# A change to a kernel

A Trainium2 kernel in raw Bass. Each change is traced through the code before it is run; then its result is given, and at the end why.

## The inputs

From the reference program:

~~~python
kernel_name = 'mk_adaln_attn_ffn_d1_seqx_r8_1b65b6'
~~~

The reference program's inputs, by name, type and shape:

~~~text
x: float32 [4, 256, 128]
cond_1024: float32 [4, 128]
L0_cond_w_q: float32 [128, 128]
L0_cond_b_q: float32 [128]
L0_cond_w_k: float32 [128, 128]
L0_cond_b_k: float32 [128]
L0_cond_w_v: float32 [128, 128]
L0_cond_b_v: float32 [128]
L0_cond_w_o: float32 [128, 128]
L0_cond_b_o: float32 [128]
L0_cond_w_f1: float32 [128, 512]
L0_cond_b_f1: float32 [512]
L0_cond_w_f2: float32 [512, 128]
L0_cond_b_f2: float32 [128]
L0_cond_w_ada: float32 [128, 768]
L0_cond_b_ada: float32 [768]
L0_attn_W_dq: float32 [128, 32]
L0_attn_W_uq: float32 [32, 128]
L0_attn_W_dkv: float32 [128, 32]
L0_attn_W_uk: float32 [32, 128]
L0_attn_W_uv: float32 [32, 128]
L0_attn_W_o: float32 [128, 128]
L0_cond2_Wx: float32 [128, 512]
L0_cond2_Wh: float32 [128, 512]
L0_cond2_b: float32 [512]
L0_ffn_w1: float32 [128, 512]
L0_ffn_b1: float32 [512]
L0_ffn_w2: float32 [512, 128]
L0_ffn_b2: float32 [128]
~~~

## The kernel

This version passes the check below. Parts that the changes do not touch are left out, as marked.

~~~python
import math
from contextlib import ExitStack
import concourse.bass as bass
from concourse import mybir
ALU = mybir.AluOpType
ACT = mybir.ActivationFunctionType
AX = mybir.AxisListType
F32 = mybir.dt.float32
F16 = mybir.dt.float16
BF16 = mybir.dt.bfloat16
B, S, D, H = 4, 256, 128, 16
HD = D // H
FF = 512
P = 128
HALVES = S // P
TILES = B * HALVES
GROUP = 4
NG = H // GROUP
FC = FF // P
# ... lines 20 to 34 left out
SLOTS = 4
(X_SQ, ARG, IS_SMALL, LN_MINUS, LN_PLUS, N_SQ, ALPHA, V_FACTOR, NORM_SQ, U_NORM,
 XY, TANH_N, Y_FACTOR, Y_SQ, X_WEIGHT, U_WEIGHT, DENOM, F1_FACTOR, ROOT, NEWTON, GUARDED) = range(21)
# ... lines 38 to 45 stand in the diff
BIAS_ROWS = BF16_PARTS * 4
def adaln_attention_lstm_ffn(nc, x, cond, w_q, b_q, w_k, b_k, w_v, b_v, w_o, b_o, w_f1, b_f1, w_f2, b_f2,
                             w_ada, b_ada, W_dq, W_uq, W_dkv, W_uk, W_uv, W_o, Wx, Wh, b_g, w1, b1, w2, b2, out):
    with ExitStack() as ctx:
        def sb(name, shape, dt=F32):
            return ctx.enter_context(nc.sbuf_tensor(name, shape, dt))
        def ps(name, shape, dt=F32):
            return ctx.enter_context(nc.psum_tensor(name, shape, dt))
        def sem(name):
            return ctx.enter_context(nc.semaphore(name))
        ident = sb("ident", [P, P])
        identb = sb("identb", [P, P], BF16)
        identh = sb("identh", [P, P], F16)
        mask = sb("mask", [P, GROUP, P], BF16)
# ... lines 60 to 72 left out
        wf2 = sb("wf2", [P, FC, D])
# ... lines 74 to 76 left out
        w_mla = sb("w_mla", [P, 3, D])
        wo_m = sb("wo_m", [P, D])
        wx = sb("wx", [P, 4, D])
# ... lines 80 to 89 stand in the diff
        b2s = sb("b2s", [1, D])
        x_tb = sb("x_tb", [P, CHUNKS, D])
        x_tm = sb("x_tm", [P, TILES, D])
# ... lines 93 to 102 left out
        qz = sb("qz", [P, H, B * S])
        pairs = qz[:].rearrange("p h n -> p (h n)").bitcast(F16)
        kS, qS = (pairs[:, i * NG * B * S:(i + 1) * NG * B * S].rearrange("p (g n) -> p g n", g=NG) for i in range(2))
        k_pair, q_pair = (pairs[:, i * TILES * H * SLOTS * HD:(i + 1) * TILES * H * SLOTS * HD].rearrange(
            "p (t h s d) -> p (t h) s d", t=TILES, s=SLOTS, d=HD) for i in range(2, 4))
        q_slab = pairs[:, H * B * S:].rearrange("p (h n) -> p h n", h=H)
        vaug = sb("vaug", [P, TILES, H, VP])
        hn = sb("hn", [P, 3, TILES, H])
        p_mla = sb("p_mla", [P, 2, 512])
        p_cond = [a[:].rearrange("p a t h d -> p a (t h d)")[:, i, :] for a in (q_sq, q_tm) for i in range(3)]
        oTs = sb("oTs", [P, 2, S])
        rd = sb("rd", [P, 2, HALVES, GROUP])
        rdm = sb("rdm", [P, 2, GROUP])
# ... lines 116 to 121 left out
        mx = sb("mx", [P, 2, GROUP])
        pt_mla = q_sq[:].rearrange("p a t h d -> p (a t h d)")[:, 1024:2048].rearrange("p (a n) -> p a n", a=2)
        q_tm_flat = q_tm[:].rearrange("p a t h d -> p (a t h d)")
# ... lines 125 to 136 stand in the diff
        o_sb = tb[:, 0:2, :]
        xT = x1_tm[:].rearrange("p t n -> p (t n)")
        oT = qT[:].rearrange("p t n -> p (t n)")
        bank = ps("bank", [P, 8, 512])
# ... lines 141 to 211 left out
        mx_ready = sem("mx_ready")
        mp_ready = sem("mp_ready")
        mt_mm = sem("mt_mm")
        mt_ready = sem("mt_ready")
        mpv_mm = sem("mpv_mm")
        mo_copied = sem("mo_copied")
        mo_turned = sem("mo_turned")
        mo_normed = sem("mo_normed")
        moT_mm = sem("moT_mm")
        moT_ready = sem("moT_ready")
# ... lines 222 to 225 left out
        wox_mm = sem("wox_mm")
        wox_ready = sem("wox_ready")
        x_turned = sem("x_turned")
# ... lines 229 to 241 stand in the diff
        y_ready = sem("y_ready")
        stored = [sem("stored_even"), sem("stored_odd")]
        block = ctx.enter_context(nc.Block())
        qk_f = q_tm[:].rearrange("p a t h d -> p (a t h) d")
        def doubled(a):
            return a.unsqueeze(2).to_broadcast([P, TILES * H, 2, HD])
        x_tiles = x.rearrange("b (h p) d -> p (b h) d", p=P)
        x_steps = x.rearrange("b (c t) d -> b t c d", t=STEPS)
        out_steps = out.rearrange("b (c t) d -> c t b d", t=STEPS)
# ... lines 251 to 259 left out
        UNITS += [(1, g, b, i) for g in range(NG) for b in range(B) for i in range(2)]
        GROUPS = [(half, g, b) for half in range(HALVES) for g in range(NG) for b in range(B)]
# ... lines 262 to 272 stand in the diff
        LAST = len(PIECES) - 1
# ... lines 274 to 279 stand in the diff
            return g if g < FIRST_UNITS else FIRST_UNITS + 2 * (g - FIRST_UNITS) + 1
        def blocks(m):
            half, g, b, i = UNITS[m]
            if half == 0:
                return [(GROUP * g + j, j, 0) for j in range(GROUP)]
            return [(GROUP * g + 2 * i + j, 2 * i + j, kc) for j in range(2) for kc in range(2)]
# ... lines 286 to 288 left out
        def _(sp):
# ... lines 290 to 310 left out
            for w_s, w_d in ((wx, Wx), (wh, Wh)):
                src = w_d.rearrange("k (g n) -> k g n", g=4)
                sp.dma_start(w_s[:, 0, :], src[:, 2, :]).then_inc(ld_rnn, 16)
                sp.dma_start(w_s[:, 1:3, :], src[:, 0:2, :]).then_inc(ld_rnn, 16)
                sp.dma_start(w_s[:, 3, :], src[:, 3, :]).then_inc(ld_rnn, 16)
# ... lines 316 to 319 left out
            sp.dma_start(w1s[:], w1).then_inc(ld_rnn, 16)
            sp.dma_start(b1s[:], column(b1, FC), allow_slow_non_contiguous=True).then_inc(ld_rnn, 16)
            sp.dma_start(w2s[:], w2.rearrange("(c p) d -> p c d", p=P)).then_inc(ld_rnn, 16)
            sp.dma_start(b2s[:], row(b2)).then_inc(ld_rnn, 16)
            for bb in range(B):
                sp.dma_start(x_tb[bb:P:B, :, :], x_steps[bb]).then_inc(ld_xtb, 16)
            sp.wait_ge(zeros, 2)
            for g in range(NG):
                sp.wait_ge(qT_ready, g + 1)
                for j in range(GROUP):
                    rows = slice(SLOTS * HD * j, SLOTS * HD * (j + 1))
                    sp.dma_start(q_slab[rows, GROUP * g + j, :], qS[rows, g, :]).then_inc(slab_group[g], 16)
            sp.wait_ge(bias_part, 2 * BF16_PARTS - 1)
            sp.dma_start(bg_rows[:], bg_parts).then_inc(bias_ready, 16)
            sp.wait_ge(zeros, 3)
            sp.wait_ge(mq_ready, 2)
            for h in range(H):
                sp.dma_start(qz[h * HD:(h + 1) * HD, h, :], flat(qT[h * HD:(h + 1) * HD])).then_inc(qz_group[h // GROUP], 16)
            for p, (c, a, z) in enumerate(PIECES):
                sp.wait_ge(y_ready, p + 1)
                sp.dma_start(out_steps[c, a // B:z // B], o_sb[a:z, c % 2, :]).then_inc(stored[c % 2], 16)
# ... lines 341 to 343 left out
        def _(pool):
            nc.gpsimd.memset(ident[:], 0.0).then_inc(consts, 1)
            nc.gpsimd.memset(mask[:], 0.0).then_inc(consts, 1)
            nc.gpsimd.memset(gate_cols[:], 0.0).then_inc(consts, 1)
            nc.gpsimd.memset(ones[:], 1.0).then_inc(consts, 1)
            pool.wait_ge(consts, 4)
            nc.gpsimd.affine_select(out=ident[:], in_=ident[:], compare_op=ALU.not_equal, fill=1.0, base=0,
                                    pattern=[[-1, P]], channel_multiplier=1).then_inc(consts, 1)
            nc.gpsimd.affine_select(out=mask[:], in_=mask[:], compare_op=ALU.is_ge, fill=MASKED, base=0,
                                    pattern=[[0, GROUP], [-1, P]], channel_multiplier=1).then_inc(consts, 1)
            pool.wait_ge(consts, 5)
            nc.gpsimd.tensor_copy(identb[:], ident[:]).then_inc(consts, 1)
            nc.gpsimd.tensor_copy(identh[:], ident[:]).then_inc(consts, 1)
            nc.gpsimd.memset(vaug[:], 0.0).then_inc(vaug_zero, 1)
            pool.wait_ge(vaug_zero, 1)
            nc.gpsimd.memset(vaug[:, :, :, HD:HD + 1], HEADS_UP).then_inc(zeros, 1)
            for h in range(H):
# ... lines 361 to 367 stand in the diff
            nc.gpsimd.memset(qz[:], 0.0).then_inc(zeros, 1)
            pool.wait_ge(pv_mm, B * NG)
            nc.gpsimd.memset(vaug[:, :, :, HD:HD + 1], 1.0).then_inc(zeros, 1)
            pool.wait_ge(w_ready, 4)
            bias = bg[:].rearrange("a g n -> a (g n)")
            for i in range(BF16_PARTS):
                part = bg_parts[:, 4 * i:4 * i + 4, :].rearrange("a g n -> a (g n)")
                nc.gpsimd.tensor_copy(part, bias).then_inc(bias_part, 1)
                pool.wait_ge(bias_part, 2 * i + 1)
# ... lines 377 to 383 stand in the diff
            act.dma_start(x_tm[:], x_tiles).then_inc(ld_x, 16)
            taken = [0, 0, 0]
            def col(k):
                return small[:, k, :]
            def root(a, y):
# ... lines 389 to 393 left out
                nc.scalar.activation(y, y, ACT.Exp, scale=-0.5).then_inc(roots_out, 1)
            def squared(src):
                for k in range(2):
                    taken[2] += 1
                    act.wait_ge(sq_in, taken[2])
                    ts = slice(TILES // 2 * k, TILES // 2 * (k + 1))
                    nc.scalar.activation(flat(tb[:, ts]), flat(src[:, ts]), ACT.Square).then_inc(sq_out, 1)
            def front_roots(k):
                root(col(ARG), col(ROOT))
                act.wait_ge(ratio_ready, k)
                nc.scalar.activation(col(LN_PLUS), col(ARG), ACT.Ln, bias=1.0)
                nc.scalar.activation(col(LN_MINUS), col(ARG), ACT.Ln, bias=1.0, scale=-1.0).then_inc(ln_ready, 1)
                root(col(ARG), col(ROOT))
            def join_roots(k):
# ... lines 408 to 413 left out
                nc.scalar.activation(col(TANH_N), col(U_NORM), ACT.Tanh).then_inc(tanh_out, 1)
            nc.scalar.preload_act_table_set(LN_EXP)
            for k, (a, z) in enumerate(ADA_PARTS):
                n = z - a
                for i in range(B * n // 512):
                    act.wait_ge(ada_mm, B // 2 * k + i + 1)
                    per = 512 // n
# ... lines 421 to 439 left out
            for g in range(NG):
                act.wait_ge(q_turned, g + 1)
                nc.scalar.activation(qS[:, g, :], bank[:, NG + g, :].bitcast(F16), ACT.Copy).then_inc(qT_ready, 1)
            for w in range(2 * B * NG):
# ... lines 444 to 447 left out
                nc.scalar.activation(p_cond[w % 6], bank[:, 2 * pair:2 * pair + 2, :].rearrange("p k n -> p (k n)"),
                                     ACT.Exp, scale=SCALE / QK_SCALE ** 2).then_inc(exp_done, 1)
# ... lines 450 to 459 left out
            for w in (wx, bg):
                for g0, g1, f in ((0, 3, .5), (3, 4, 1.)):
                    nc.scalar.mul(w[:, g0:g1, :], w[:, g0:g1, :], A_SCALE * f).then_inc(w_ready, 1)
            for g0, g1, f in ((0, 3, .5), (3, 4, 1.)):
# ... lines 464 to 469 stand in the diff
            squared(v_tm)
            root(col(GUARDED), col(V_FACTOR))
# ... lines 472 to 482 left out
            nc.scalar.activation(wox[:].rearrange("p g n -> p (g n)"), bank[:, 5, :], ACT.Copy).then_inc(wox_ready, 1)
# ... lines 484 to 486 left out
            for k in range(2):
                act.wait_ge(mq_mm, k + 1)
                nc.scalar.mul(flat(qT[:, 4 * k:4 * k + 4, :]), bank[:, 2 + k, :], SCALE).then_inc(mq_ready, 1)
# ... lines 490 to 504 stand in the diff
                    act.wait_ge(mpv_mm, m - 1)
                nc.scalar.activation(pt_mla[:, m % 2, :], bank[:, 2 + m % 2, :], ACT.Copy).then_inc(mt_ready, 1)
            for m in range(FIRST_UNITS):
                m_exp(m)
# ... lines 509 to 538 stand in the diff
        @block.vector
        def _(vec):
            counts = {}
            def go(ins, signal=None):
                s = dve if signal is None else signal
                ins.then_inc(s, 1)
                counts[id(s)] = counts.get(id(s), 0) + 1
                return s
            def done(s=dve):
                vec.wait_ge(s, counts[id(s)])
            def step(ins, signal=None):
                done(go(ins, signal))
            V = nc.vector
            def wide(a):
                return a.unsqueeze(2).to_broadcast([P, TILES, D])
            def statistics(src):
                for t in range(TILES):
                    go(V.bn_stats(st6[:, t, :], src[:, t, :]))
                done()
                for t in range(TILES):
                    go(V.bn_aggr(mv[:, t, :], st6[:, t, :]))
                done()
# ... lines 561 to 563 left out
            step(V.tensor_scalar(ada_b[:, D:2 * D], ada_b[:, D:2 * D], 1.0, None, ALU.add))
# ... lines 565 to 665 left out
            for t in range(TILES):
                vec.wait_ge(qkv_mm, t + 1)
                V.scalar_tensor_tensor(q_tm[:, :, t].rearrange("p a h d -> p a (h d)"),
                                       bank[:, 2 + t % 4, 0:3 * D].rearrange("p (a n) -> p a n", a=3), small[:, V_FACTOR, t:t + 1],
                                       bqkv[:], ALU.mult, ALU.add).then_inc(qkv_ready, 1)
# ... lines 671 to 685 left out
            for a in (0, 1):
                V.scalar_tensor_tensor(q_f[:, a * n:a * n + n, :], q_f[:, a * n:a * n + n, :], QK_SCALE,
                                       hn_g[:, a * n:a * n + n].unsqueeze(2).to_broadcast([P, n, HD]), ALU.mult, ALU.mult).then_inc(qk_scaled, 1)
            vec.wait_ge(zeros, 1)
            V.tensor_tensor(vaug[:].rearrange("p t h v -> p (t h) v")[:, :, 0:HD], q_f[:, 2 * n:3 * n, :],
                            hn_g[:, 2 * n:3 * n].unsqueeze(2).to_broadcast([P, TILES * H, HD]), ALU.mult).then_inc(vaug_ready, 1)
            vec.wait_ge(qk_scaled, 2)
            vec.wait_ge(q_high, 1)
            V.tensor_tensor(q_pair[:, :, 2:SLOTS, :], doubled(q_f[:, 0:n, :]), q_pair[:, :, 0:2, :], ALU.subtract).then_inc(q_low, 1)
            vec.wait_ge(k_high, 1)
            V.tensor_tensor(k_pair[:, :, 1:SLOTS:2, :], doubled(q_f[:, n:2 * n, :]), k_pair[:, :, 0:SLOTS:2, :], ALU.subtract).then_inc(k_low, 1)
            for g in range(NG):
                vec.wait_ge(k_turned, g + 1)
                V.tensor_copy(kS[:, g, :], bank[:, g, :].bitcast(F16)).then_inc(kT_ready, 1)
            def o_copy(u):
# ... lines 701 to 703 left out
                V.tensor_copy(oTs[:, u % 2, :], bank[:, 4 + u % 2, 0:S]).then_inc(o_copied, 1)
            def o_norm(u):
                vec.wait_ge(o_turned, u + 1)
                g, bb = divmod(u, B)
                tr = bank[:, 6 + u % 2, 0:S].rearrange("p (h j v) -> p h j v", h=HALVES, j=GROUP)
                step(V.reciprocal(rd[:, u % 2], tr[:, :, :, HD]))
                o4 = o_tm[:].rearrange("p t (g j d) -> p t g j d", g=NG, d=HD)
                V.tensor_tensor(o4[:, HALVES * bb:HALVES * bb + HALVES, g], tr[:, :, :, 0:HD],
                                rd[:, u % 2].unsqueeze(3).to_broadcast([P, HALVES, GROUP, HD]), ALU.mult).then_inc(o_normed, 1)
# ... lines 713 to 733 left out
            for t in range(TILES):
# ... lines 735 to 738 left out
                V.tensor_tensor(f1_tm[t % 2], bank[:, 2 + t % 2, :], bf1_all[:], ALU.add).then_inc(f1_biased, 1)
# ... lines 740 to 747 left out
            for t in range(TILES):
                go(V.scalar_tensor_tensor(ta[:, t, :], bank[:, 6 + t // 4, (t % 4) * P:(t % 4 + 1) * P], small[:, F1_FACTOR, t:t + 1], bf2[:], ALU.mult, ALU.add),
# ... lines 750 to 757 left out
            def m_max(m):
# ... lines 759 to 761 left out
                if m >= 2:
                    vec.wait_ge(mp_ready, m - 1)
                V.tensor_reduce(mx[:, m % 2, 0:512 // n], bank[:, m % 2, :].rearrange("p (j n) -> p j n", n=n), AX.X, ALU.max,
                                negate=True).then_inc(mx_ready, 1)
            def m_weights(m):
# ... lines 767 to 773 stand in the diff
                    vec.wait_ge(mo_turned, g - 1)
                V.tensor_copy(oTs[:, g % 2, 0:P], bank[:, 4, 0:P]).then_inc(mo_copied, 1)
# ... lines 776 to 782 stand in the diff
                                rdm[:, g % 2].unsqueeze(2).to_broadcast([P, GROUP, HD]), ALU.mult).then_inc(mo_normed, 1)
            def m_oT(half):
                vec.wait_ge(moT_mm, half + 1)
                for a, z in ((0, STEPS), (STEPS, P)):
                    V.tensor_copy(oT[:, half * 512 + a * B:half * 512 + z * B].rearrange("p (t b) -> p t b", b=B),
                                  bank[:, 0, :].rearrange("p (b t) -> p t b", b=B)[:, a:z, :]).then_inc(moT_ready, 1)
            m_max(0)
            for m in range(FIRST_UNITS):
                if m + 1 < FIRST_UNITS:
# ... lines 792 to 794 left out
                if m >= 2:
                    m_norm(m - 2)
# ... lines 797 to 803 stand in the diff
                vec.wait_ge(y_mm, p + 1)
# ... lines 805 to 811 stand in the diff
                    yield lambda: m_max(FIRST_UNITS + m)
                if w == 0 and 2 <= m <= SECOND_UNITS + 1:
                    yield lambda: m_weights(FIRST_UNITS + m - 2)
                if w == 1 and m >= 4 and m % 2 == 0 and m <= SECOND_UNITS + 2:
                    yield lambda: m_out(FIRST_UNITS + (m - 4) // 2)
                if w == 1 and m >= 5 and m % 2 == 1 and m <= SECOND_UNITS + 3:
                    yield lambda: m_norm(FIRST_UNITS + (m - 5) // 2)
# ... lines 819 to 839 stand in the diff
        @block.tensor
        def _(pe):
            T = nc.tensor
            pe.wait_ge(consts, 5)
            pe.wait_ge(ld_ada, 48)
            T.transpose(bank[:, 0, 0:B], cond4[:], ident[0:B, 0:B]).then_inc(cond_t, 1)
            pe.wait_ge(cond_ready, 2)
            for k, (a, z) in enumerate(ADA_PARTS):
                per = 512 // (z - a)
                for bb in range(B):
                    y = bank[:, 1 + 2 * k + bb // per, bb % per * (z - a):(bb % per + 1) * (z - a)]
                    T.matmul(y, ones[:], ada_b[:, a:z], start=True, stop=False)
                    ins = T.matmul(y, condR[:, bb], ada_w[:, a:z], start=False, stop=True)
                    if bb % per == per - 1:
                        ins.then_inc(ada_mm, 1)
            def turn8(src, base, signal, ready=None, count=0):
                for k in range(2):
                    if ready is not None:
                        pe.wait_ge(ready, count + k + 1)
                    for t in range(4):
                        ins = T.transpose(bank[:, base + k, t * P:(t + 1) * P], src(4 * k + t), ident[:])
# ... lines 861 to 863 left out
            for t in range(TILES):
# ... lines 865 to 867 left out
                T.matmul(bank[:, 2 + t % 4, 0:3 * D], vT[:, t, :], wqkv[:].rearrange("p a n -> p (a n)"), start=True, stop=True).then_inc(qkv_mm, 1)
# ... lines 869 to 876 left out
            def scores(w):
# ... lines 878 to 881 left out
                if w % (2 * B) == 0:
                    pe.wait_ge(slab_group[g], 16 * GROUP)
# ... lines 884 to 939 left out
            T.transpose(bank[0:64, 4, 0:P], wd[:].rearrange("p a n -> p (a n)"), ident[:]).then_inc(wd_turned, 1)
# ... lines 941 to 946 left out
            def f1_product(t):
                if t >= 2:
                    pe.wait_ge(f1_biased, t - 1)
                T.matmul(bank[:, 2 + t % 2, :], vT[:, t, :], wf1[:], start=True, stop=True).then_inc(f1_mm, 1)
# ... lines 951 to 972 left out
            T.transpose(bank[:, 4, 0:P], wo_m[:], ident[:]).then_inc(wo_turned, 1)
            pe.wait_ge(woT_ready, 1)
            T.matmul(bank[:, 5, :], woT, wx[:].rearrange("p g n -> p (g n)"), start=True, stop=True).then_inc(wox_mm, 1)
            turn8(lambda t: v_tm[:, t, :], 0, co_turned, cond_out)
            pe.wait_ge(w_mla_ready, 2)
            for j, signal in ((0, mq_mm), (1, mk_mm)):
                for k in range(2):
                    pe.wait_ge(co_ready, k + 1)
                    T.matmul(bank[:, 2 + 2 * j + k, :], w_mla[:, j, :], flat(vT[:, 4 * k:4 * k + 4, :]), start=True, stop=True).then_inc(signal, 1)
            for k in range(2):
                for t in range(4):
                    ins = T.matmul(bank[:, 6 + k, t * P:(t + 1) * P], vT[:, 4 * k + t, :], w_mla[:, 2, :], start=True, stop=True)
                ins.then_inc(mv_mm, 1)
            kT_flat = flat(kT[:])
            def m_scores(m, part=None):
                half, g, b, i = UNITS[m]
                n = P * (half + 1)
                per = 512 // n
                if m == FIRST_UNITS and part == 0:
                    pe.wait_ge(moT_ready, 2)
                if part in (None, 0) and m >= 2:
                    pe.wait_ge(mp_ready, m - 1)
                js = range(per) if part is None else [part]
                for j in js:
                    h = GROUP * g + 2 * i + j
                    T.matmul(bank[:, m % 2, j * n:(j + 1) * n], qz[:, h, b * S + half * P:b * S + half * P + P],
                             kT_flat[:, b * S:b * S + n], start=(j == 0), stop=True, skip_group_check=True)
                    if half == 1:
                        ins = T.matmul(bank[:, m % 2, (j + 1) * n - P:(j + 1) * n], identb[:], mask[:, 0, :], start=False, stop=True,
                                       skip_group_check=True)
                if half == 0:
                    ins = T.matmul(bank[:, m % 2, :], identb[:], mask[:], start=False, stop=True, skip_group_check=True)
                if js[-1] == per - 1:
                    ins.then_inc(ms_mm, 1)
            def m_turn(m, blocks=range(4)):
# ... lines 1008 to 1016 stand in the diff
                half, _, b, _ = UNITS[m]
                g = group_of(m)
                if parts[0] == 0:
# ... lines 1020 to 1025 stand in the diff
                                   start=(kc == 0), stop=(kc == half), tile_position=(0, VP * j))
                if parts[-1] == 3:
                    ins.then_inc(mpv_mm, 1)
            def m_back(g):
# ... lines 1030 to 1054 stand in the diff
                for t in range(4):
                    ins = T.transpose(bank[:, k, t * P:(t + 1) * P], x_tb[:, 4 * k + t, :], ident[:])
                ins.then_inc(x_turned, 1)
            pe.wait_ge(mv_ready, 1)
# ... lines 1059 to 1065 stand in the diff
            m_scores(0)
            for m in range(FIRST_UNITS):
                if m + 1 < FIRST_UNITS:
                    if (m + 1) % B == 0:
                        pe.wait_ge(qz_group[(m + 1) // B], 16 * GROUP)
                    m_scores(m + 1)
                if m >= 1:
                    m_values(m - 1)
                m_turn(m)
                if m >= 2:
# ... lines 1076 to 1086 stand in the diff
                    pe.wait_ge(hist_ready, STEPS * c + z // B)
# ... lines 1088 to 1158 stand in the diff
        'L0_cond2_Wx', 'L0_cond2_Wh', 'L0_cond2_b', 'L0_ffn_w1', 'L0_ffn_b1', 'L0_ffn_w2', 'L0_ffn_b2']
def kernel(**inputs):
    import numpy as np
# ... lines 1162 to 1169 left out
    args.append(nc.dram_tensor("out_y", (B, S, D), F32, kind="ExternalOutput").ap())
# ... lines 1171 to 1173 left out
~~~

## The check

Each version is built for the chip and then run in the instruction-level simulator with its race detector on. The run must end, and the outputs must be finite and agree with the reference within bounds. A version can fail by a data race, a semaphore race, a deadlock, NaN or inf, wrong values, a read of memory that it has not written, or a refusal by the build. The simulator fills memory that was never written with NaN and refuses most reads of bytes that still belong to an earlier tile.

## Change 1, to the kernel above

~~~diff
--- before.py
+++ after.py
@@ -38,8 +38,9 @@
 SMALL_COLS = 21
 STEPS = 32
 CHUNKS = S // STEPS
-GW = 4 * B
-H_SCALE = 4096.0
+H_SCALE = 2.0
+ROUNDER = 1.5 * 2.0 ** 13
+SMALLEST = 1e-20
 W_SCALE = 16.0
 A_SCALE = H_SCALE * W_SCALE
 BF16_PARTS = 3
@@ -80,10 +81,11 @@
         wh = sb("wh", [P, 4, D])
         bg = sb("bg", [1, 4, D])
         bg_rows = sb("bg_rows", [BIAS_ROWS, D], BF16)
-        gate_cols = sb("gate_cols", [BIAS_ROWS, STEPS * GW], BF16)
+        gate_cols = sb("gate_cols", [BIAS_ROWS, STEPS, 4, B], BF16)
         wox = sb("wox", [P, 4, D])
         wha = sb("wha", [P, 4, D], F16)
         whb = sb("whb", [P, 4, D], F16)
+        whn = sb("whn", [P, 4, D], F16)
         w1s = sb("w1s", [P, FF])
         b1s = sb("b1s", [P, FC])
         w2s = sb("w2s", [P, FC, D])
@@ -125,12 +127,14 @@
         wdT = q_tm_flat[0:64, 0:P]
         woT = q_tm_flat[:, 0:P]
         bg_parts = p_mla[0:1].rearrange("p a n -> p (a n)").bitcast(BF16)[:, 0:BIAS_ROWS * D].rearrange("p (r n) -> p r n", n=D)
-        gates = sb("gates", [P, 2, 5 * B])
-        so = sb("so", [P, 2, B])
-        pr = sb("pr", [P, 2, 2 * B])
-        th = sb("th", [P, 2, B])
-        ha = sb("ha", [P, 2, B], F16)
-        hb = sb("hb", [P, 2, B], F16)
+        keep = sb("keep", [P, 2, B])
+        emit = sb("emit", [P, 2, B])
+        cell_f = sb("cell_f", [P, 2, B, 4])
+        cell_a = sb("cell_a", [P, 2, B, 4])
+        cell = sb("cell", [P, 2, B, 4])
+        hid_f = sb("hid_f", [P, 2, B, 5])
+        hid_a = sb("hid_a", [P, 2, B, 5])
+        hid = sb("hid", [P, 2, B, 5], F16)
         h0 = sb("h0", [P, B])
         hist = v_tm[:].rearrange("p t n -> p (t n)").rearrange("p (t b) -> p t b", b=B)
         gel = ta[:].rearrange("p (a f) n -> p a f n", a=2)
@@ -229,13 +233,18 @@
         xT_ready = sem("xT_ready")
         w_ready = sem("w_ready")
         h_ready = sem("h_ready")
-        hb_ready = sem("hb_ready")
         hist_ready = sem("hist_ready")
-        gates_mm = sem("gates_mm")
-        gates_act = sem("gates_act")
+        keep_mm = sem("keep_mm")
+        emit_mm = sem("emit_mm")
+        new_mm = sem("new_mm")
+        keep_act = sem("keep_act")
+        emit_act = sem("emit_act")
+        new_act = sem("new_act")
+        kept = sem("kept")
         c_new = sem("c_new")
         th_act = sem("th_act")
-        p_ready = sem("p_ready")
+        sig_ready = sem("sig_ready")
+        inv_ready = sem("inv_ready")
         ff_mm = sem("ff_mm")
         gel_ready = sem("gel_ready")
         y_mm = sem("y_mm")
@@ -262,11 +271,11 @@
         FIRST_UNITS = B * NG
         SECOND_UNITS = 2 * B * NG
         ADA_PARTS = ((0, 2 * D), (2 * D, 6 * D))
-        INPUTS_AT = {STEPS - 4: (0, 3), STEPS - 3: (3, 6), STEPS - 2: (6, 9)}
-        free_steps = [t for t in range(S) if t % STEPS not in INPUTS_AT]
-        slot_of = {t: divmod(i, 3) for i, t in enumerate(free_steps)}
+        INPUT_PARTS = 11
+        INPUTS_FROM = 17
+        slot_of = {t: divmod(t, 3) for t in range(3 * (SECOND_UNITS + 4))}
         NO_SLOT = (S, 0)
-        TAIL_FROM = free_steps[3 * (SECOND_UNITS + 3) + 2]
+        TAIL_FROM = 3 * (SECOND_UNITS + 3) + 2
         FFN_FROM = S // 2
         FFN_EVERY = 16
         PIECES = [(c, 0, P) for c in range(CHUNKS - 1)] + [(CHUNKS - 1, 0, P - VP), (CHUNKS - 1, P - VP, P)]
@@ -274,6 +283,26 @@
         FFN_STEPS = [FFN_FROM + FFN_EVERY * c for c in range(CHUNKS - 1)] + [S - VP // B]
         ffn_of = {t0 + i: (p, i) for p, t0 in enumerate(FFN_STEPS) for i in range(min(FFN_EVERY, S - t0))}
         NO_PIECE = (LAST, S)
+        UP_AT = ({i: range(i, i + 1) for i in range(FC)}, {i: range(2 * i, 2 * i + 2) for i in range(2)})
+        GELU_AT = ({i + 1: range(i, i + 1) for i in range(FC)}, {2: range(FC)})
+        DOWN_AT = ({i + 4: range(i, i + 1) for i in range(FC + 2)}, {2: range(0, 2), 3: range(2, 4), 4: range(4, 6)})
+        RESULT_AT = (11, 7)
+        def squeezed(p):
+            return int(p == LAST - 1)
+        def keep_bank(c):
+            return bank[:, 3 + c // 4, (c % 4) * P:(c % 4 + 1) * P].rearrange("p (t b) -> p t b", b=B)
+        def emit_bank(c):
+            return bank[:, 5 - c // 4 * 4, (c % 4) * P:(c % 4 + 1) * P].rearrange("p (t b) -> p t b", b=B)
+        def new_bank(c):
+            return bank[:, 6 + c // 2 % 2, (c % 2) * 2 * P:(c % 2 + 1) * 2 * P].rearrange("p (t g b) -> p t g b", g=2, b=B)
+        def turn_bank(m):
+            return 2 + m % 2 if m < FIRST_UNITS else 2
+        def back_bank(g):
+            return bank[:, 5, 0:P] if g < FIRST_UNITS else bank[:, 4, P:2 * P]
+        def up_bank(c):
+            return bank[:, c % 2 * 3, :]
+        def down_bank(c):
+            return bank[:, 2, c % 2 * D:(c % 2 + 1) * D]
         def group_of(m):
             return m if m < FIRST_UNITS else FIRST_UNITS + (m - FIRST_UNITS) // 2
         def last_unit(g):
@@ -361,7 +390,8 @@
                 ins = nc.gpsimd.memset(q_slab[:, h, :], 0.0)
             ins.then_inc(zeros, 1)
             for i in range(BF16_PARTS):
-                nc.gpsimd.affine_select(out=gate_cols[:], in_=gate_cols[:], compare_op=ALU.not_equal, fill=1.0, base=-4 * i,
+                cols = gate_cols[:].rearrange("r t g b -> r (t g b)")
+                nc.gpsimd.affine_select(out=cols, in_=cols, compare_op=ALU.not_equal, fill=1.0, base=-4 * i,
                                         pattern=[[0, STEPS], [-1, 4], [0, B]], channel_multiplier=1).then_inc(consts, 1)
                 pool.wait_ge(consts, 9 + i)
             pool.wait_ge(score_mm, 2 * B * NG)
@@ -377,7 +407,7 @@
                 if i < BF16_PARTS - 1:
                     nc.gpsimd.tensor_tensor(bias, bias, part, ALU.subtract).then_inc(bias_part, 1)
                     pool.wait_ge(bias_part, 2 * i + 2)
-            pool.wait_ge(w_ready, 7)
+            pool.wait_ge(w_ready, 8)
             nc.gpsimd.tensor_tensor(whb[:], wh[:], wha[:], ALU.subtract).then_inc(w_ready, 1)
         @block.scalar
         def _(act):
@@ -464,6 +494,7 @@
                 nc.scalar.mul(wh[:, g0:g1, :], wh[:, g0:g1, :], W_SCALE * f).then_inc(w_ready, 1)
             act.wait_ge(w_ready, 6)
             nc.scalar.activation(wha[:].rearrange("p g n -> p (g n)"), wh[:].rearrange("p g n -> p (g n)"), ACT.Copy).then_inc(w_ready, 1)
+            nc.scalar.mul(whn[:].rearrange("p g n -> p (g n)"), wh[:].rearrange("p g n -> p (g n)"), -1.0).then_inc(w_ready, 1)
             nc.scalar.mul(h0[:], condT[:], H_SCALE).then_inc(w_ready, 1)
             nc.scalar.preload_act_table_set(LN_EXP)
             front_roots(2)
@@ -490,15 +521,19 @@
             for k in range(2):
                 act.wait_ge(x_turned, k + 1)
                 nc.scalar.activation(xT[:, 512 * k:512 * k + 512], bank[:, k, :], ACT.Copy).then_inc(xT_ready, 1)
-            def m_exp(m):
-                act.wait_ge(mx_ready, m + 1)
-                if m >= 2:
-                    act.wait_ge(mt_mm, m - 1)
+            def m_exp(m, part=None):
                 n = P * (UNITS[m][0] + 1)
-                for j in range(512 // n):
+                per = 512 // n
+                js = range(per) if part is None else [part]
+                if js[0] == 0:
+                    act.wait_ge(mx_ready, m + 1)
+                    if m >= 2:
+                        act.wait_ge(mt_mm, m - 1)
+                for j in js:
                     ins = nc.scalar.activation(p_mla[:, m % 2, j * n:(j + 1) * n], bank[:, m % 2, j * n:(j + 1) * n],
                                                ACT.Exp, bias=mx[:, m % 2, j:j + 1])
-                ins.then_inc(mp_ready, 1)
+                if js[-1] == per - 1:
+                    ins.then_inc(mp_ready, 1)
             def m_weights(m):
                 act.wait_ge(mt_mm, m + 1)
                 if m >= 2:
@@ -509,30 +544,36 @@
                 if m:
                     m_weights(m - 1)
             m_weights(FIRST_UNITS - 1)
-            def gelu(p):
+            def gelu(p, fs=range(FC)):
                 c, a, z = PIECES[p]
-                act.wait_ge(ff_mm, p + 1)
-                if 2 <= p < LAST:
+                if fs[0] == 0 and 2 <= p < LAST:
                     act.wait_ge(y_mm, p - 1)
-                for f in range(FC):
-                    nc.scalar.activation(gel[:, c % 2, f, a:z], bank[:, c % 2, f * P + a:f * P + z], ACT.Gelu,
-                                         scale=1.0 / H_SCALE, bias=b1s[:, f:f + 1]).then_inc(gel_ready, 1)
+                for f in fs:
+                    act.wait_ge(ff_mm, FC * p + f + 1)
+                    nc.scalar.activation(gel[:, c % 2, f, a:z], up_bank(c)[:, f * P + a:f * P + z], ACT.Gelu,
+                                         scale=-1.0 / H_SCALE, bias=b1s[:, f:f + 1]).then_inc(gel_ready, 1)
             def act_jobs(t):
                 m, w = slot_of.get(t, NO_SLOT)
-                if w == 0 and 1 <= m <= SECOND_UNITS:
-                    yield lambda: m_exp(FIRST_UNITS + m - 1)
+                if w in (0, 1) and 1 <= m <= SECOND_UNITS:
+                    yield lambda: m_exp(FIRST_UNITS + m - 1, w)
                 p, i = ffn_of.get(t, NO_PIECE)
-                if i == 2:
-                    yield lambda: gelu(p)
+                if i in GELU_AT[squeezed(p)]:
+                    yield lambda: gelu(p, GELU_AT[squeezed(p)][i])
             for t in range(S):
                 k = t % 2
-                src = bank[:, 6 + (t // STEPS) % 2, (t % STEPS) * GW:(t % STEPS + 1) * GW]
+                c, i = divmod(t, STEPS)
                 if t == 0:
                     act.wait_ge(c_new, 1)
-                act.wait_ge(gates_mm, t + 1)
-                nc.scalar.activation(gates[:, k, 0:GW], src, ACT.Tanh, scale=1.0 / A_SCALE).then_inc(gates_act, 1)
+                act.wait_ge(keep_mm, t + 1)
+                nc.scalar.activation(keep[:, k, :], keep_bank(c)[:, i], ACT.Tanh, scale=1.0 / A_SCALE).then_inc(keep_act, 1)
+                act.wait_ge(emit_mm, t + 1)
+                nc.scalar.activation(emit[:, k, :], emit_bank(c)[:, i], ACT.Tanh, scale=1.0 / A_SCALE).then_inc(emit_act, 1)
+                act.wait_ge(new_mm, t + 1)
+                nc.scalar.activation(cell_f[:, k, :, 1:3].rearrange("p b s -> p s b"), new_bank(c)[:, i], ACT.Tanh,
+                                     scale=1.0 / A_SCALE).then_inc(new_act, 1)
                 act.wait_ge(c_new, t + 2)
-                nc.scalar.activation(th[:, k, :], gates[:, 1 - k, 4 * B:5 * B], ACT.Tanh, scale=0.5).then_inc(th_act, 1)
+                nc.scalar.activation(hid_a[:, k, :, 0:4:3], cell[:, k, :, 3].unsqueeze(2).to_broadcast([P, B, 2]), ACT.Tanh,
+                                     scale=-1.0).then_inc(th_act, 1)
                 for job in act_jobs(t):
                     job()
             gelu(LAST)
@@ -767,7 +808,7 @@
                 vec.wait_ge(mt_mm, m + 1)
                 if m >= 2:
                     vec.wait_ge(mpv_mm, m - 1)
-                V.tensor_copy(pt_mla[:, m % 2, :], bank[:, 2 + m % 2, :]).then_inc(mt_ready, 1)
+                V.tensor_copy(pt_mla[:, m % 2, :], bank[:, turn_bank(m), :]).then_inc(mt_ready, 1)
             def m_out(g):
                 vec.wait_ge(mpv_mm, last_unit(g) + 1)
                 if g >= 2:
@@ -776,7 +817,7 @@
             def m_norm(g):
                 half, hg, b = GROUPS[g]
                 vec.wait_ge(mo_turned, g + 1)
-                tr = bank[:, 5, 0:P].rearrange("p (j v) -> p j v", j=GROUP)
+                tr = back_bank(g).rearrange("p (j v) -> p j v", j=GROUP)
                 step(V.reciprocal(rdm[:, g % 2], tr[:, :, HD]))
                 o4 = o_tm[:].rearrange("p t (g j d) -> p t g j d", g=NG, d=HD)
                 V.tensor_tensor(o4[:, HALVES * b + half, hg], tr[:, :, 0:HD],
@@ -797,7 +838,15 @@
             m_out(FIRST_UNITS - 1)
             m_norm(FIRST_UNITS - 2)
             m_norm(FIRST_UNITS - 1)
-            step(V.memset(gates[:], 0.0), c_new)
+            for tile in (cell_f, cell_a, cell, hid_f, hid_a):
+                go(V.memset(tile[:], 0.0))
+            done()
+            go(V.memset(cell_f[:, :, :, 3], 0.5))
+            go(V.memset(cell_a[:, :, :, 0:2], 1.0))
+            go(V.memset(hid_f[:, :, :, 2], -1.0))
+            go(V.memset(hid_a[:, :, :, 1:3], ROUNDER))
+            done()
+            step(V.memset(keep[:], 0.0), c_new)
             m_oT(0)
             def result(p):
                 c, a, z = PIECES[p]
@@ -805,7 +854,7 @@
                 vec.wait_ge(ld_xtb, 64)
                 if 2 <= p < LAST:
                     vec.wait_ge(stored[c % 2], 16 * (c // 2))
-                V.tensor_tensor(o_sb[a:z, c % 2, :], bank[a:z, 2 + c % 2, 0:D], x_tb[a:z, c, :], ALU.add).then_inc(y_ready, 1)
+                V.tensor_tensor(o_sb[a:z, c % 2, :], down_bank(c)[a:z], x_tb[a:z, c, :], ALU.add).then_inc(y_ready, 1)
             def vec_jobs(t):
                 m, w = slot_of.get(t, NO_SLOT)
                 if w == 2 and m < SECOND_UNITS:
@@ -819,21 +868,26 @@
                 if t == TAIL_FROM + 1:
                     yield lambda: m_oT(1)
                 p, i = ffn_of.get(t, NO_PIECE)
-                if i == 7:
+                if i == RESULT_AT[squeezed(p)]:
                     yield lambda: result(p)
             for t in range(S):
                 k = t % 2
-                vec.wait_ge(gates_act, t + 1)
-                V.scalar_tensor_tensor(pr[:, k, :], gates[:, k, B:3 * B], 1.0, gates[:, k, 3 * B:5 * B], ALU.add, ALU.mult).then_inc(p_ready, 1)
-                V.tensor_scalar(so[:, k, :], gates[:, k, 0:B], 1.0, 0.5 * H_SCALE, ALU.add, ALU.mult)
-                vec.wait_ge(p_ready, t + 1)
-                V.scalar_tensor_tensor(gates[:, 1 - k, 4 * B:5 * B], pr[:, k, B:2 * B], 0.5, pr[:, k, 0:B], ALU.mult, ALU.add).then_inc(c_new, 1)
+                vec.wait_ge(keep_act, t + 1)
+                V.scalar_tensor_tensor(cell_a[:, k, :, 2], keep[:, k, :], 1.0, cell[:, 1 - k, :, 3], ALU.add, ALU.mult).then_inc(kept, 1)
+                vec.wait_ge(emit_act, t + 1)
+                V.tensor_scalar(hid_f[:, k, :, 1:5:3], emit[:, k, :].unsqueeze(2).to_broadcast([P, B, 2]), 1.0, SMALLEST,
+                                ALU.add, ALU.max).then_inc(sig_ready, 1)
+                vec.wait_ge(new_act, t + 1)
+                vec.wait_ge(kept, t + 1)
+                V.tensor_tensor_scan(cell[:, k].rearrange("p b s -> p (b s)"), cell_f[:, k].rearrange("p b s -> p (b s)"),
+                                     cell_a[:, k].rearrange("p b s -> p (b s)"), 0.0, ALU.mult, ALU.add).then_inc(c_new, 1)
+                vec.wait_ge(sig_ready, t + 1)
+                V.reciprocal(hid_f[:, k, :, 3], hid_f[:, k, :, 1]).then_inc(inv_ready, 1)
                 vec.wait_ge(th_act, t + 1)
-                V.tensor_tensor(ha[:, k, :], so[:, k, :], th[:, k, :], ALU.mult).then_inc(h_ready, 1)
-                hs = hist[:, t, :]
-                V.tensor_tensor(hs, so[:, k, :], th[:, k, :], ALU.mult).then_inc(hist_ready, 1)
-                vec.wait_ge(hist_ready, t + 1)
-                V.tensor_tensor(hb[:, k, :], hs, ha[:, k, :], ALU.subtract).then_inc(hb_ready, 1)
+                vec.wait_ge(inv_ready, t + 1)
+                V.tensor_tensor_scan(hid[:, k].rearrange("p b s -> p (b s)"), hid_f[:, k].rearrange("p b s -> p (b s)"),
+                                     hid_a[:, k].rearrange("p b s -> p (b s)"), 0.0, ALU.mult, ALU.add).then_inc(h_ready, 1)
+                V.tensor_tensor(hist[:, t, :], hid_f[:, k, :, 1], hid_a[:, k, :, 0], ALU.mult).then_inc(hist_ready, 1)
                 for job in vec_jobs(t):
                     job()
             result(LAST)
@@ -1008,9 +1062,9 @@
                 if blocks[0] == 0:
                     pe.wait_ge(mp_ready, m + 1)
                     if m >= 2:
-                        pe.wait_ge(mt_ready, m - 1)
+                        pe.wait_ge(mt_ready, m - 1 if m < FIRST_UNITS else m)
                 for i in blocks:
-                    ins = T.transpose(bank[:, 2 + m % 2, i * P:(i + 1) * P], p_mla[:, m % 2, i * P:(i + 1) * P], ident[:])
+                    ins = T.transpose(bank[:, turn_bank(m), i * P:(i + 1) * P], p_mla[:, m % 2, i * P:(i + 1) * P], ident[:])
                 if blocks[-1] == 3:
                     ins.then_inc(mt_mm, 1)
             def m_values(m, parts=range(4)):
@@ -1020,6 +1074,8 @@
                     pe.wait_ge(mt_ready, m + 1)
                     if g >= 1:
                         pe.wait_ge(mo_copied, g)
+                    if g >= FIRST_UNITS:
+                        pe.wait_ge(mo_normed, g - 1 + (m - FIRST_UNITS) % 2)
                 for i in parts:
                     h, j, kc = blocks(m)[i]
                     ins = T.matmul(bank[VP * j:VP * j + VP, 4, 0:P], vaug[:, HALVES * b + kc, h, :], pt_mla[:, m % 2, i * P:(i + 1) * P],
@@ -1030,25 +1086,33 @@
                 pe.wait_ge(mo_copied, g + 1)
                 if g >= 1:
                     pe.wait_ge(mo_normed, g)
-                T.transpose(bank[:, 5, 0:P], oTs[:, g % 2, 0:P], ident[:]).then_inc(mo_turned, 1)
+                T.transpose(back_bank(g), oTs[:, g % 2, 0:P], ident[:]).then_inc(mo_turned, 1)
             def m_turn_out(half):
                 pe.wait_ge(mo_normed, (half + 1) * FIRST_UNITS)
                 for b in range(B):
                     ins = T.transpose(bank[:, 0, b * P:(b + 1) * P], o_tm[:, HALVES * b + half, :], ident[:])
                 ins.then_inc(moT_mm, 1)
-            def inputs_of(c, parts):
-                acc = bank[:, 6 + c % 2, :]
-                by_gate = acc.rearrange("p (t g b) -> p t g b", g=4, b=B)
-                cols = slice(c * P, (c + 1) * P)
-                for i in parts:
-                    if i == 0:
-                        T.matmul(acc, bg_rows[:], gate_cols[:], start=True, stop=True, skip_group_check=True)
-                    elif i <= 4:
-                        T.matmul(by_gate[:, :, i - 1, :], wx[:, i - 1, :], xT[:, cols], start=False, stop=True, skip_group_check=True)
-                    else:
-                        if i == 5 and c in (0, 1, 4):
-                            pe.wait_ge(moT_ready, (1, 2, None, None, 4)[c])
-                        T.matmul(by_gate[:, :, i - 5, :], wox[:, i - 5, :], oT[:, cols], start=False, stop=True, skip_group_check=True)
+            gate_outs = (emit_bank, lambda c: new_bank(c)[:, :, 0, :], keep_bank, lambda c: new_bank(c)[:, :, 1, :])
+            def bias_of(c, gates):
+                if gates == "keep":
+                    T.matmul(keep_bank(c), bg_rows[:], gate_cols[:, :, 2, :], start=(c % 4 == 0), stop=True, skip_group_check=True)
+                elif gates == "emit":
+                    T.matmul(emit_bank(c), bg_rows[:], gate_cols[:, :, 0, :], start=(c % 4 == 0), stop=True, skip_group_check=True)
+                else:
+                    T.matmul(new_bank(c), bg_rows[:], gate_cols[:, :, 1:4:2, :], start=(c % 2 == 0), stop=True, skip_group_check=True)
+            def input_of(c, gate):
+                T.matmul(gate_outs[gate](c), wx[:, gate, :], xT[:, c * P:(c + 1) * P], start=False, stop=True, skip_group_check=True)
+            def attended_of(c, gate):
+                T.matmul(gate_outs[gate](c), wox[:, gate, :], oT[:, c * P:(c + 1) * P], start=False, stop=True, skip_group_check=True)
+            def inputs_of(c, i):
+                if i < 3:
+                    bias_of(c, ("keep", "emit", "new")[i])
+                elif i < 7:
+                    input_of(c, i - 3)
+                else:
+                    if i == 7 and c in (1, 4):
+                        pe.wait_ge(moT_ready, 2 if c == 1 else 4)
+                    attended_of(c, i - 7)
             pe.wait_ge(ld_xtb, 64)
             for k in range(2):
                 pe.wait_ge(co_ready, k + 1)
@@ -1059,7 +1123,9 @@
             pe.wait_ge(bias_ready, 16)
             pe.wait_ge(consts, 11)
             pe.wait_ge(xT_ready, 2)
-            inputs_of(0, range(0, 5))
+            bias_of(0, "new")
+            for gate in (1, 3):
+                input_of(0, gate)
             pe.wait_ge(mk_ready, 2)
             pe.wait_ge(qz_group[0], 16 * GROUP)
             pe.wait_ge(zeros, 4)
@@ -1076,11 +1142,17 @@
                     m_back(m - 2)
             m_values(FIRST_UNITS - 1)
             m_back(FIRST_UNITS - 2)
+            bias_of(0, "keep")
+            input_of(0, 2)
             m_back(FIRST_UNITS - 1)
             m_turn_out(0)
+            bias_of(0, "emit")
+            input_of(0, 0)
             pe.wait_ge(wox_ready, 1)
-            inputs_of(0, range(5, 9))
-            pe.wait_ge(w_ready, 9)
+            pe.wait_ge(moT_ready, 1)
+            for gate in range(4):
+                attended_of(0, gate)
+            pe.wait_ge(w_ready, 10)
             def ffn_up(p, fs=range(FC)):
                 c, a, z = PIECES[p]
                 if fs[0] == 0:
@@ -1088,71 +1160,71 @@
                     if p >= 2:
                         pe.wait_ge(gel_ready, FC * (p if p == LAST else p - 1))
                 for f in fs:
-                    ins = T.matmul(bank[:, c % 2, f * P + a:f * P + z], w1s[:, f * P:(f + 1) * P],
-                                   hist[:, c * STEPS + a // B:c * STEPS + z // B, :].rearrange("p t b -> p (t b)"), start=True, stop=True)
-                if fs[-1] == FC - 1:
-                    ins.then_inc(ff_mm, 1)
+                    T.matmul(up_bank(c)[:, f * P + a:f * P + z], w1s[:, f * P:(f + 1) * P],
+                             hist[:, c * STEPS + a // B:c * STEPS + z // B, :].rearrange("p t b -> p (t b)"), start=True, stop=True).then_inc(ff_mm, 1)
             def ffn_down(p, parts):
                 c, a, z = PIECES[p]
-                y = bank[a:z, 2 + c % 2, 0:D]
+                y = down_bank(c)[a:z]
                 at = dict(tile_position=(0, a)) if z - a <= VP else {}
                 for i in parts:
                     if i == 0:
-                        if 2 <= p < LAST:
-                            pe.wait_ge(y_ready, p - 1)
+                        if 1 <= p < LAST:
+                            pe.wait_ge(y_ready, p)
                         T.matmul(y, ones[:, a:z], b2s[:], start=True, stop=False, **at)
+                    elif i == 1:
                         T.matmul(y, oT[:, c * P + a:c * P + z], wo_m[:], start=False, stop=False, **at)
                     else:
-                        pe.wait_ge(gel_ready, FC * p + i)
-                        ins = T.matmul(y, gel[:, c % 2, i - 1, a:z], w2s[:, i - 1, :], start=False, stop=(i == FC), **at)
-                if parts[-1] == FC:
+                        pe.wait_ge(gel_ready, FC * p + i - 1)
+                        ins = T.matmul(y, gel[:, c % 2, i - 2, a:z], w2s[:, i - 2, :], start=False, stop=(i == FC + 1), **at)
+                if parts[-1] == FC + 1:
                     ins.then_inc(y_mm, 1)
             def pe_jobs(t):
                 m, w = slot_of.get(t, NO_SLOT)
-                if w == 0 and 3 <= m <= SECOND_UNITS + 2:
-                    yield lambda: m_values(FIRST_UNITS + m - 3, range(3, 4))
-                if w == 0 and m < SECOND_UNITS:
-                    yield lambda: m_scores(FIRST_UNITS + m, 0)
-                if w == 0 and m >= 5 and m % 2 == 1 and m <= SECOND_UNITS + 3:
-                    yield lambda: m_back(FIRST_UNITS + (m - 5) // 2)
-                if w == 1 and m < SECOND_UNITS:
-                    yield lambda: m_scores(FIRST_UNITS + m, 1)
-                if w == 1 and 1 <= m <= SECOND_UNITS:
-                    yield lambda: m_turn(FIRST_UNITS + m - 1, range(0, 1))
+                if w in (0, 1) and m < SECOND_UNITS:
+                    yield lambda: m_scores(FIRST_UNITS + m, w)
+                if w == 1 and 2 <= m <= SECOND_UNITS + 1:
+                    yield lambda: m_values(FIRST_UNITS + m - 2, range(0, 2))
                 if w == 2 and 1 <= m <= SECOND_UNITS:
-                    yield lambda: m_turn(FIRST_UNITS + m - 1, range(1, 4))
+                    yield lambda: m_turn(FIRST_UNITS + m - 1)
                 if w == 2 and 2 <= m <= SECOND_UNITS + 1:
-                    yield lambda: m_values(FIRST_UNITS + m - 2, range(0, 3))
+                    yield lambda: m_values(FIRST_UNITS + m - 2, range(2, 4))
+                if w == 2 and m >= 4 and m % 2 == 0 and m <= SECOND_UNITS + 2:
+                    yield lambda: m_back(FIRST_UNITS + (m - 4) // 2)
                 if t == TAIL_FROM:
                     yield lambda: m_turn_out(1)
-                if t % STEPS in INPUTS_AT and t < S - STEPS:
-                    yield lambda: inputs_of(t // STEPS + 1, range(*INPUTS_AT[t % STEPS]))
                 p, i = ffn_of.get(t, NO_PIECE)
-                if i in (0, 1):
-                    yield lambda: ffn_up(p, range(2 * i, 2 * i + 2))
-                if i in (2, 3, 4):
-                    yield lambda: ffn_down(p, (range(0, 1), range(1, 3), range(3, 5))[i - 2])
+                if i in UP_AT[squeezed(p)]:
+                    yield lambda: ffn_up(p, UP_AT[squeezed(p)][i])
+                if i in DOWN_AT[squeezed(p)]:
+                    yield lambda: ffn_down(p, DOWN_AT[squeezed(p)][i])
+                i = t % STEPS - INPUTS_FROM
+                if 0 <= i < INPUT_PARTS and t < S - STEPS:
+                    yield lambda: pe.wait_ge(new_act, t + 1)
+                    yield lambda: inputs_of(t // STEPS + 1, i)
+            keep_gate, emit_gate, new_gates = range(2, 3), range(0, 1), range(1, 4, 2)
             for t in range(S):
                 k = (t + 1) % 2
-                acc = bank[:, 6 + (t // STEPS) % 2, (t % STEPS) * GW:(t % STEPS + 1) * GW]
+                c, i = divmod(t, STEPS)
                 if t:
                     pe.wait_ge(h_ready, t)
-                def add(w, h):
-                    for g in range(4):
-                        ins = T.matmul(acc[:, g * B:(g + 1) * B], w[:, g, :], h, start=False, stop=True, skip_group_check=True)
+                def add(gates):
+                    for gate in gates:
+                        acc = gate_outs[gate](c)[:, i]
+                        if t == 0:
+                            ins = T.matmul(acc, wh[:, gate, :], h0[:], start=False, stop=True, skip_group_check=True)
+                        else:
+                            T.matmul(acc, wha[:, gate, :], hid[:, k, :, 2], start=False, stop=True, skip_group_check=True)
+                            T.matmul(acc, whb[:, gate, :], hid[:, k, :, 2], start=False, stop=True, skip_group_check=True)
+                            ins = T.matmul(acc, whn[:, gate, :], hid[:, k, :, 4], start=False, stop=True, skip_group_check=True)
                     return ins
-                if t == 0:
-                    add(wh, h0[:]).then_inc(gates_mm, 1)
-                else:
-                    add(wha, ha[:, k, :])
-                    add(whb, ha[:, k, :])
-                    pe.wait_ge(hb_ready, t)
-                    add(wha, hb[:, k, :]).then_inc(gates_mm, 1)
+                add(keep_gate).then_inc(keep_mm, 1)
+                add(emit_gate).then_inc(emit_mm, 1)
+                add(new_gates).then_inc(new_mm, 1)
                 for job in pe_jobs(t):
                     job()
-            ffn_down(LAST, range(0, 1))
+            ffn_down(LAST, range(0, 2))
             ffn_up(LAST)
-            ffn_down(LAST, range(1, FC + 1))
+            ffn_down(LAST, range(2, FC + 2))
 _INS = ['x', 'cond_1024', 'L0_cond_w_q', 'L0_cond_b_q', 'L0_cond_w_k', 'L0_cond_b_k', 'L0_cond_w_v', 'L0_cond_b_v',
         'L0_cond_w_o', 'L0_cond_b_o', 'L0_cond_w_f1', 'L0_cond_b_f1', 'L0_cond_w_f2', 'L0_cond_b_f2', 'L0_cond_w_ada',
         'L0_cond_b_ada', 'L0_attn_W_dq', 'L0_attn_W_uq', 'L0_attn_W_dkv', 'L0_attn_W_uk', 'L0_attn_W_uv', 'L0_attn_W_o',
~~~

### Trace

1. The hunks, in order.
   - Constants: GW goes, H_SCALE becomes 2.0, ROUNDER and SMALLEST are new.
   - SBUF: gate_cols becomes 4-D, `whn` is added, and keep/emit/cell*/hid* replace gates/so/pr/th/ha/hb.
   - Semaphores: split per gate (keep, emit, new), plus kept, sig_ready, inv_ready.
   - Schedule: contiguous slots, 11 input parts from step 17, and bank maps for keep, emit, new, turn, back, up and down.
   - Pool: affine_select runs on a flat view, and the w_ready wait moves to 8.
   - ACT: whn is added, m_exp and gelu are split, three gate activations run per step.
   - DVE: turn_bank/back_bank, new memsets, result from down_bank, and two scans per step.
   - PE: turn/value waits change, inputs are split, ff_mm counts per f, and the recurrence has three products per gate.

2. Cell arithmetic. Per batch cell_f is [0, i, g, 0.5] and cell_a is [1, 1, kept, 0]. The scan gives 1, then 1+i, then g(1+i)+kept, then half of it. With kept = (1+f)·c_prev and i, f being tanh of half the gate, this is the LSTM cell. Weight columns 0 to 3 are o, i, f, g by the loads and the .5/1 scaling, which matches emit = 0, keep = 2 and new = 1, 3. The zero in column 0 cuts off the preceding batch.

3. Hidden arithmetic. T = tanh(c), E = 1+o. hid_f = [0, E, -1, 1/E, E] and hid_a = [-T, R, R, -T, 0]. The states are -T; R-ET; round(ET); round/E - T; round - ET. The spacing at R = 12288 is 2^-10, so the rounded value, at most 2, is exact in fp16. The last state is the negated remainder, and whn = -wh turns it back. For E = 1e-20 the rounded value is 0 and the states stay finite. hist = -ET = -2h; the gelu scale -1/H_SCALE restores the sign and size. Values hold.

4. Are all scan operands written first? The five tiles are zeroed and awaited by `done()`. The constant columns follow, another `done()`, then `step(V.memset(keep...), c_new)`. ACT waits c_new 1 before its first write. cell[1] is zero for t=0.

5. DVE hazards.
   - The kept operation reads the cell of step t-1. ACT waited `c_new, t+1` in step t-1, before its keep_act number t+1, so the read is covered.
   - The scan waits new_act and kept; the reciprocal waits sig_ready; the second scan waits th_act and inv_ready.
   - The hist product reads hid_f column 1 and hid_a column 0, both already awaited.
   - ACT overwrites hid_a[k] two steps later after `c_new, t+2`, which a later instruction on the FIFO VectorE queue signals.
   - hid[k] is rewritten after PE's products of the step between, because th_act of that step follows new_mm.

6. w_ready. wx and bg give 4, wh gives 6, wha 7, whn 8, h0 9, whb 10. Pool waits 8 and PE waits 10. These agree.

7. Banks before the loop. New(0) starts bank 6 after mv_ready. keep(0) starts bank 3 after m_values(15), which waited mt_ready 16, the copy out of bank 3. emit(0) starts bank 5 after m_turn_out(0) waited mo_normed 16, the reads of bank 5. `attended_of` waits moT_ready 1, which the vector engine gives before its loop.

8. Start flags. keep and emit start at c=0 and 4, new at even c. At c=1 keep writes other columns of bank 3 whose bits the start cleared, so it overwrites them and then accumulates. c=4 puts emit in bank 1, keep in bank 4 and new in bank 6, from t=113. New bank 6 was last read for c=1. No partial sum is lost.

9. Do attention units still own banks 1 and 4 at t=113? Slots have three steps; m_back ends at m=34, m_norm at m=35, w=1, t=106. TAIL_FROM = 107, where PE waits mo_normed 32. PE is therefore past all those readers before step 113.

10. Bank 4 holds values (0:128) and turned outputs (128:256). For group 17, unit i=0 waits mo_copied 17 and mo_normed 16; m_back(16) comes after it in slot 4. Unit i=1 in slot 5 waits mo_normed 17, the norm of group 16. The vector job sits in that same step and depends only on PE work already issued, so there is no cycle. Value groups kc=0,1 finish inside one call, so a transpose never clears an open group.

11. Bank 2 turning: m_turn(m) waits mt_ready m, the previous copy. m_weights comes at w=0, the next turn at w=2. Bank 2 later serves ffn_down, which waits `y_ready, p`, so the result of the other half has been read. LAST writes partitions 96:128 beside a read of 0:96, a different quadrant.

12. Inputs against gate reads in one bank: `pe.wait_ge(new_act, t + 1)` puts them after keep, emit and new reads of step t; the next reads wait later PE signals. Parts end at t%32 = 27, before the next chunk.

13. FFN. Piece 0 starts at 128 in bank 0, whose m_oT(1) read is behind moT_ready 4 at t=120. Piece 1 uses bank 3 at 144, when keep has moved to bank 4. Reuse waits gel_ready 4(p-1), or 4p for LAST. ff_mm reaches 4p+f+1 in order. Pieces are 9; p=7 starts at 248 with hist_ready 248 and result at 255.

14. Does gelu(f) collide with ffn_up of a later f? Piece 0: PE writes f=0..3 at steps 128..131, ACT reads f=0 at the end of step 129. At step 130 PE writes columns 256:384 of bank 0 after h_ready 130, which follows th_act, not gelu. No semaphore orders that read with the write, though the bytes differ. The Trainium skill's PSUM page makes a collision two engines on one bank × quadrant at the same time. After th_act, ACT needs about 300 ns for 128 elements by the skill's ScalarE figures; PE must first see the scan finish and then issue twelve gate products, each with a floor of about 25 ns. The order is thus by timing, with some margin, not by a wait. At step 129 f=1 follows new_mm at once, while gelu(0) needs two more activations and a scan before it.

15. Shapes: the new-gate bias output is [128,32,2,4] with a matching gate_cols slice of 256 columns. The activation pairs [P,2,B] with [P,2,B]. The scans take contiguous 16 and 20 elements in SBUF from partition 0. The fp16 scan output is a plain write of each state. SBUF grows by about 1.5 KiB; the total cannot be formed from the printed lines.

16. Forecast. Values, counts and waits close. The riskiest access is the ffn_up write into a bank whose earlier columns gelu still reads: no semaphore orders the two, but the bytes are disjoint and `pe.wait_ge(h_ready, t)` plus the gate products separate them in time. A bank-wide detector that demands a wait would make it a data race. A pass is the more likely result.

Verdict before the run: it passes the check (chance of passing: 60 in 100).

### Result

The version failed with a data race.

~~~text
PsumBankConflict: PSUM bank conflict (core 0): Activation READ(bank) and the earlier PE WRITE(bank) both use PSUM bank 0, partitions 0-31, and nothing orders them: the earlier instruction is PE instruction #2692 and engine Activation is only synchronized with PE instructions through #2691.
Prior Instruction I-10778 :  PE Matmult out=[dt.float32@bank_set+128:[[4096, 128], [1, 128]]] in=[dt.float32@v_tm_set:[[1024, 128], [1, 128]], dt.float32@w1s_set+128:[[512, 128], [1, 128]]] start_tensor_calc=True stop_tensor_calc=True tile_size=(128, 128) tile_position=(0, 0)  update:S[ff_mm]++1
Current Instruction I-1808 : ACT Activation wait:S[ff_mm]>=1 out=[dt.float32@ta_set:[[1024, 128], [1, 128]]] in=[dt.float32@bank_set:[[4096, 128], [1, 128]], dt.float32@b1s_set:[[4, 128], [1, 1]], -0.5, 0] func=ActivationFunctionType.Gelu  update:S[gel_ready]++1
~~~

## Trying a fix

Step 14 found it: the Gelu read of bank 0 (`wait:S[ff_mm]>=1`) is synchronized through PE #2691, while PE #2692 writes f=1 at `bank_set+128`. A repair needs reads after all FC writes, so `GELU_AT` must also move; waiting alone would deadlock. Piece LAST-1 and `gelu(LAST)` share the slip.

~~~diff
--- before.py
+++ after.py
@@ -285,5 +285,5 @@
         NO_PIECE = (LAST, S)
         UP_AT = ({i: range(i, i + 1) for i in range(FC)}, {i: range(2 * i, 2 * i + 2) for i in range(2)})
-        GELU_AT = ({i + 1: range(i, i + 1) for i in range(FC)}, {2: range(FC)})
+        GELU_AT = ({i + FC - 1: range(i, i + 1) for i in range(FC)}, {2: range(FC)})
         DOWN_AT = ({i + 4: range(i, i + 1) for i in range(FC + 2)}, {2: range(0, 2), 3: range(2, 4), 4: range(4, 6)})
         RESULT_AT = (11, 7)
@@ -550,5 +550,5 @@
                     act.wait_ge(y_mm, p - 1)
                 for f in fs:
-                    act.wait_ge(ff_mm, FC * p + f + 1)
+                    act.wait_ge(ff_mm, FC * (p + 1))
                     nc.scalar.activation(gel[:, c % 2, f, a:z], up_bank(c)[:, f * P + a:f * P + z], ACT.Gelu,
                                          scale=-1.0 / H_SCALE, bias=b1s[:, f:f + 1]).then_inc(gel_ready, 1)
~~~

Every Gelu now follows all four products of its piece, and the next writer of that bank already waits gel_ready. Gelus fall at i=3..6, after the last product at i=3 and before their down products at i=6..9; the squeezed piece issues its products at i=0 and 1, before i=2. No wait cycle appears and no count or space changes. The remaining risk is a fault hidden behind the first, in another shared bank or in the values. Chance of passing: 83 in 100.

The patched version passed the check.

The pass bears out the bank order and shows no other fault at this check; the version was not run on a chip. It cures the fault, giving up the overlap of a piece's gelus with its later up products. "A repair needs reads after all FC writes" is too strong: a later write could instead wait for the earlier read. "no count or space changes" is false of the awaited `ff_mm` count. "Piece LAST-1 and `gelu(LAST)` share the slip" holds only for `gelu(LAST)`. Piece LAST-1 issues its products at i=0 and 1, before the gate products of i=2, and its gelus at i=2 come after ACT has waited for those gate products, so they were ordered already. No run isolated `GELU_AT` or `gelu(LAST)`.

## Why change 1 failed

The rule is that of the PSUM page: TensorE writing and ScalarE reading one bank × quadrant at once collide even at disjoint columns, with wrong data. Before change 1, `act.wait_ge(ff_mm, p + 1)` kept them apart, its signal sent after the last product of the piece. On a chip, nothing guarantees separation in the failing version, but whether the two overlap depends on timing, so harm is possible and unproven.

The trace in hindsight. Step 14 reached the place and misjudged it. It noted that "No semaphore orders that read with the write", and even that "At step 129 f=1 follows new_mm at once", the pair reported. It then accepted order by timing, "with some margin". Step 16 kept disjoint bytes as a ground for passing, although step 14 had stated the bank × quadrant rule. Its other ground, `h_ready` and the gate products, is absent after the loop: there `ffn_up(LAST)` issues its four products back to back, while change 1's `gelu(LAST)` waits for them one at a time.

The margin was also miscounted. This gelu takes `bias=b1s[:, f:f + 1]`, a pointer operand, which the ScalarE figures put at about 386 ns for 128 elements, not 300. Twelve products at a 25 ns floor give 300 ns. In any case the check asks for order, which elapsed time does not give.

The code showed the need: change 1 itself adds `pe.wait_ge(new_act, t + 1)` before the input products, whose columns also differ from those being read. In the patched version the step 130 pair that step 14 named is ordered too.

To carry over. When a change splits one completion signal per PSUM bank into one per column block, check that each ScalarE or VectorE access is ordered, by a wait or a chain of waits, against every TensorE write to the same bank and quadrant, later blocks included. Disjoint columns and estimated durations do not order them.
